# Two hypergraph convolutions with ReLU, layer normalisation and a normalised residual

A Trainium2 kernel in raw Bass, and a series of changes to it. Each change is traced through the code, then its result is given.

The kernel handles N items as a software pipeline: each engine runs the same sequence of slots, and the slot of item i also does early work for items i+1 and i+2 and late work for items i-1 and i-2. SyncE loads `x` and `adj` into two alternating buffers and stores the results; TensorE does the transposes and matmuls into PSUM banks; VectorE, ScalarE and GPSIMD split float32 values into high and low parts; VectorE and ScalarE also evacuate PSUM and compute the statistics. Two slots before item 0, with a `setup` step between them on TensorE, VectorE and ScalarE, fill the pipeline and prepare W1, W2 and gamma; the work on beta ends in the slot of item 0. All order between engines comes from counting semaphores, raised by the producing instruction and awaited at literal counts or at values computed by `ones_`, `tiles` and `loads`. Several PSUM banks carry more than one tensor in turn, for example `ys` for `w2_ps` and `y_ps`, and `qs` for `wcol_ps`, `beta_ps` and `q_ps`.

## The inputs

The reference program's inputs, by name, type and shape:

~~~text
x: float32 [32, 256, 256]
adj: float32 [32, 256, 256]
L0_gnn_W1: float32 [512, 256]
L0_gnn_b1: float32 [512]
L0_gnn_gamma: float32 [512]
L0_gnn_beta: float32 [512]
L0_gnn_W2: float32 [256, 512]
L0_gnn_b2: float32 [256]
~~~

## The kernel

This version passes the check below.

~~~python
from contextlib import ExitStack
import concourse.bass as bass
from concourse import mybir
ALU = mybir.AluOpType
ACT = mybir.ActivationFunctionType
F32 = mybir.dt.float32
F32R = mybir.dt.float32r
BF16 = mybir.dt.bfloat16
AX_X = mybir.AxisListType.X
P = 128
EPS = 1e-5
TINY = 1.1754944e-38
SUMS = 32
def hypergraph_resnorm_kernel(nc, x, adj, W1, b1, gamma, beta, W2, b2, out):
    N, C, DI = x.shape
    DH = W1.shape[0]
    DO = W2.shape[0]
    CT, ET, DT, HT_, OT = C // P, C // P, DI // P, DH // P, DO // P
    assert C == 2 * P and DI == DO == 2 * P and DH == 4 * P and N % 2 == 0 and N >= 12
    x_rows = x.rearrange("n (p t) d -> n p t d", t=CT)
    adj_rows = adj.rearrange("n (p t) e -> n p t e", t=CT)
    out_rows = out.rearrange("n (p t) d -> n p t d", t=CT)
    with ExitStack() as ctx:
        def sb(name, shape, dt=F32):
            return ctx.enter_context(nc.sbuf_tensor(name, shape, dt))
        def bank(name, shape):
            return ctx.enter_context(nc.psum_tensor(name, shape, F32))
        def sem(name):
            return ctx.enter_context(nc.semaphore(name))
        ident = sb("ident", [P, P])
        ident_b = sb("ident_b", [P, P], BF16)
        ones = sb("ones", [P, P])
        eps = sb("eps", [P, 1])
        w1_in = sb("w1_in", [P, HT_, DI])
        w2_in = sb("w2_in", [P, OT, DH])
        gamma_all = sb("gamma_all", [P, DH])
        beta_all = sb("beta_all", [P, DH])
        wrow_in = sb("wrow_in", [N, C])
        b1_all = sb("b1_all", [P, DH])
        b2_all = sb("b2_all", [P, DO])
        edge_w = sb("edge_w", [P, ET, N, 2], F32R)
        w1_hi = sb("w1_hi", [P, DT, DH], F32R)
        w1_lo = sb("w1_lo", [P, DT, DH], F32R)
        w2_g = sb("w2_g", [P, OT, DH])
        w2_part = sb("w2_part", [P, OT, DH // SUMS])
        w2_mean = sb("w2_mean", [P, OT])
        w2_shift = sb("w2_shift", [P, OT])
        w2_c = sb("w2_c", [P, OT, DH])
        w2_b = sb("w2_b", [P, OT, DH])
        beta_col = sb("beta_col", [P, OT])
        beta_rep = sb("beta_rep", [P, OT, P])
        w2_hi = sb("w2_hi", [P, HT_, DO], F32R)
        w2_lo = sb("w2_lo", [P, HT_, DO], F32R)
        beta_w2 = sb("beta_w2", [P, DO])
        x_in = [sb(f"x_in{j}", [P, CT, DI]) for j in range(2)]
        adj_in = [sb(f"adj_in{j}", [P, CT, C]) for j in range(2)]
        res = [sb(f"res{j}", [P, CT, DO]) for j in range(2)]
        t_sb = [sb(f"t_sb{j}", [P, CT, DO]) for j in range(2)]
        out_sb = [sb(f"out_sb{j}", [P, CT, DO]) for j in range(2)]
        a_hi = [sb(f"a_hi{j}", [P, CT, C], F32R) for j in range(2)]
        a_lo = [sb(f"a_lo{j}", [P, CT, C], F32R) for j in range(2)]
        node_inv = [sb(f"node_inv{j}", [P, CT]) for j in range(2)]
        h = sb("h", [P, CT, C], BF16)
        ht = sb("ht", [P, ET, C], F32R)
        edge_n = sb("edge_n", [P, ET])
        edge_n1 = sb("edge_n1", [P, ET])
        edge_inv = sb("edge_inv", [P, ET])
        edge_inv_hi = sb("edge_inv_hi", [P, ET], F32R)
        edge_inv_lo = sb("edge_inv_lo", [P, ET])
        hb_hi = sb("hb_hi", [P, ET, C + 2], F32R)
        hb_lo = sb("hb_lo", [P, ET, C], F32R)
        node_w = sb("node_w", [P, CT])
        node_w1 = sb("node_w1", [P, CT])
        node_r = sb("node_r", [P, CT])
        x_hi = sb("x_hi", [P, CT, DI], F32R)
        x_lo = sb("x_lo", [P, CT, DI], F32R)
        x2 = sb("x2", [P, CT, DO])
        p_hi = sb("p_hi", [P, DT, C], F32R)
        p_lo = sb("p_lo", [P, DT, C], F32R)
        v = sb("v", [P, CT, DH])
        r = sb("r", [P, CT, DH])
        st = sb("st", [P, 2 * CT, 6])
        mv = sb("mv", [P, 2 * CT, 2])
        sd = sb("sd", [P, 2 * CT])
        sd_inv = sb("sd_inv", [P, 2 * CT])
        newton_a = sb("newton_a", [P, 2 * CT])
        newton_b = sb("newton_b", [P, 2 * CT])
        rstd = sb("rstd", [P, 2 * CT])
        shift = sb("shift", [P, CT])
        spare = sb("spare", [P, 3])
        r_hi = sb("r_hi", [P, HT_, C], F32R)
        r_lo = sb("r_lo", [P, HT_, C], F32R)
        y = sb("y", [P, CT, DO])
        y_hi = sb("y_hi", [P, CT, DO], F32R)
        y_lo = sb("y_lo", [P, CT, DO], F32R)
        zr = [bank(f"zr{k}", [P, 512]) for k in range(2)]
        ys = [bank(f"ys{t}", [P, 512]) for t in range(2)]
        aps = bank("aps", [P, CT, 512])
        qs = bank("qs", [P, 512])
        ts = ctx.enter_context(nc.psum_tensor("ts", [P, 1024], BF16))
        z_ps = zr
        r_ps = [b[:, :].rearrange("p (k c) -> p k c", k=2) for b in zr]
        y_ps = [b[:, 0:DO] for b in ys]
        a_ps = aps[:, :, 0:C]
        d_ps = aps[:, :, C:C + 2]
        p_ps = aps[:, 0, :].rearrange("p (k c) -> p k c", k=DT)
        q_ps = qs[:, :].rearrange("p (t o) -> p t o", t=CT)
        t_ps = ts[:, 0:ET * C].rearrange("p (k c) -> p k c", k=ET)
        w1_ps = zr
        w2_ps = [b[:, :].rearrange("p (k o) -> p k o", k=2) for b in ys]
        wcol_ps = qs[:, DO:DO + ET * N].rearrange("p (k n) -> p k n", k=ET)
        beta_ps = qs[:, 0:DO]
        s_wrow = sem("s_edge_weights_loaded")
        s_w1 = sem("s_w1_loaded")
        s_w2 = sem("s_w2_loaded")
        s_gamma = sem("s_gamma_loaded")
        s_beta = sem("s_beta_loaded")
        s_b1 = sem("s_b1_loaded")
        s_b2 = sem("s_b2_loaded")
        s_zeroed = sem("s_zeroed")
        s_ones = sem("s_ones_made")
        s_const = sem("s_const_made")
        s_root = sem("s_root_taken")
        s_ewT = sem("s_edge_w_transposed")
        s_ewh = sem("s_edge_w_hi")
        s_ewl = sem("s_edge_w_lo")
        s_w1T = sem("s_w1_transposed")
        s_w1h = sem("s_w1_hi")
        s_w1l = sem("s_w1_lo")
        s_w2g = sem("s_w2_gamma")
        s_w2s = sem("s_w2_sums")
        s_w2c = sem("s_w2_centred")
        s_w2T = sem("s_w2_transposed")
        s_w2h = sem("s_w2_hi")
        s_w2l = sem("s_w2_lo")
        s_w2b = sem("s_w2_beta")
        s_bsum = sem("s_beta_sums")
        s_brep = sem("s_beta_rep")
        s_bT = sem("s_beta_w2_spread")
        s_bw2 = sem("s_beta_w2")
        x_loaded = [sem(f"x_loaded{j}") for j in range(2)]
        adj_loaded = [sem(f"adj_loaded{j}") for j in range(2)]
        out_stored = [sem(f"out_stored{j}") for j in range(2)]
        h_done = sem("h_done")
        edge_w_done = sem("edge_w_done")
        T_done = sem("T_done")
        A_tile = sem("A_tile")
        P_done = sem("P_done")
        Z_tile = sem("Z_tile")
        R_half = sem("R_half")
        Y_tile = sem("Y_tile")
        Q_done = sem("Q_done")
        ht_tile = sem("ht_tile")
        edge_n1_done = sem("edge_n1_done")
        edge_inv_done = sem("edge_inv_done")
        edge_hi_done = sem("edge_hi_done")
        edge_lo_done = sem("edge_lo_done")
        hb_hi_done = sem("hb_hi_done")
        hb_lo_done = sem("hb_lo_done")
        a_hi_tile = sem("a_hi_tile")
        a_lo_tile = sem("a_lo_tile")
        node_w_tile = sem("node_w_tile")
        node_w1_done = sem("node_w1_done")
        node_r_done = sem("node_r_done")
        node_inv_done = sem("node_inv_done")
        x_hi_done = sem("x_hi_done")
        x_lo_done = sem("x_lo_done")
        x2_done = sem("x2_done")
        res_done = sem("res_done")
        p_hi_done = sem("p_hi_done")
        p_lo_done = sem("p_lo_done")
        v_tile = sem("v_tile")
        r_tile = sem("r_tile")
        st1_tile = sem("st1_tile")
        r_hi_tile = sem("r_hi_tile")
        r_lo_tile = sem("r_lo_tile")
        y_tile = sem("y_tile")
        y_hi_tile = sem("y_hi_tile")
        y_lo_tile = sem("y_lo_tile")
        t_tile = sem("t_tile")
        st2_tile = sem("st2_tile")
        mv_done = sem("mv_done")
        sd_done = sem("sd_done")
        sd_inv_done = sem("sd_inv_done")
        newton_a_done = sem("newton_a_done")
        newton_b_done = sem("newton_b_done")
        rstd_done = sem("rstd_done")
        shift_done = sem("shift_done")
        out_tile = sem("out_tile")
        def known(m, j):
            return not isinstance(m, int) or 0 <= 2 * m + j < N
        def ones_(m, j):
            return 2 * m + (j + 1)
        def tiles(m, j, t):
            return 4 * m + (2 * j + t + 1)
        def loads(m, j):
            return 16 * m + 16 * (j // 2 + 1)
        def wait(eng, s, value):
            if not isinstance(value, int) or value > 0:
                eng.wait_ge(s, value)
        def run(eng, slot, setup=None, ahead=2):
            slot(-1, 0)
            if setup:
                setup()
            slot(-1, 1)
            for m in range(2):
                slot(m, 0)
                slot(m, 1)
            whole = (N - ahead) // 2
            with eng.Fori(2, whole) as m:
                slot(m, 0)
                slot(m, 1)
            for m in range(whole, N // 2):
                slot(m, 0)
                slot(m, 1)
            slot(N // 2, 0)
            slot(N // 2, 1)
        block = ctx.enter_context(nc.Block())
        @block.sync
        def _(sp):
            def load_x(m, j):
                if known(m, j):
                    sp.dma_start(x_in[j % 2][:, :, :], x_rows[2 * m + j]).then_inc(x_loaded[j % 2], 16)
            def load_adj(m, j):
                if known(m, j):
                    sp.dma_start(adj_in[j % 2][:, :, :], adj_rows[2 * m + j]).then_inc(adj_loaded[j % 2], 16)
            def rows(a):
                return a.rearrange("(a d) -> a d", a=1).broadcast_to([P, a.shape[0]])
            load_adj(0, 0)
            load_x(0, 0)
            sp.dma_start(w1_in[:, :, :], W1.rearrange("(k p) d -> p k d", p=P)).then_inc(s_w1, 16)
            sp.dma_start(wrow_in[:, :], adj[:, 0, :]).then_inc(s_wrow, 16)
            sp.dma_start(w2_in[:, :, :], W2.rearrange("(k p) h -> p k h", p=P)).then_inc(s_w2, 16)
            sp.dma_start(gamma_all[:, :], rows(gamma)).then_inc(s_gamma, 16)
            load_adj(0, 1)
            sp.dma_start(b2_all[:, :], rows(b2)).then_inc(s_b2, 16)
            sp.dma_start(b1_all[:, :], rows(b1)).then_inc(s_b1, 16)
            sp.dma_start(beta_all[:, :], rows(beta)).then_inc(s_beta, 16)
            load_x(0, 1)
            def slot(m, j):
                if known(m, j + 4) and known(m, j + 2):
                    wait(sp, h_done, ones_(m, j + 2))
                    load_adj(m, j + 4)
                if known(m, j + 3) and known(m, j + 1):
                    wait(sp, x_hi_done, ones_(m, j + 1))
                    wait(sp, x_lo_done, ones_(m, j + 1))
                    wait(sp, x2_done, ones_(m, j + 1))
                    load_x(m, j + 3)
                if known(m, j - 2):
                    wait(sp, out_tile, tiles(m, j - 2, 1))
                    sp.dma_start(out_rows[2 * m + (j - 2)], out_sb[j % 2][:, :, :]) \
                      .then_inc(out_stored[j % 2], 16)
            run(sp, slot, ahead=4)
            sp.wait_ge(out_stored[0], 16 * (N // 2))
            sp.wait_ge(out_stored[1], 16 * (N // 2))
        @block.tensor
        def _(pe):
            def transpose_h(m, j):
                wait(pe, h_done, ones_(m, j))
                wait(pe, ht_tile, tiles(m, j - 1, 1))
                for t in range(CT):
                    for k in range(ET):
                        ins = pe.transpose(t_ps[:, k, t * P:(t + 1) * P], h[:, t, k * P:(k + 1) * P],
                                           ident_b[:, :])
                ins.then_inc(T_done, 1)
            def build_a(m, j):
                wait(pe, hb_hi_done, ones_(m, j))
                wait(pe, hb_lo_done, ones_(m, j))
                wait(pe, edge_w_done, ones_(m, j))
                wait(pe, p_lo_done, ones_(m, j - 1))
                wait(pe, node_w_tile, tiles(m, j - 1, 1))
                for t in range(CT):
                    at = slice(t * P, (t + 1) * P)
                    for k in range(ET):
                        pe.matmul(aps[:, t, 0:C + 2], ht[:, k, at], hb_hi[:, k, :], start=(k == 0),
                                  stop=False)
                        ins = pe.matmul(a_ps[:, t, :], ht[:, k, at], hb_lo[:, k, :], start=False,
                                        stop=(k == ET - 1))
                    ins.then_inc(A_tile, 1)
            def aggregate_x(m, j):
                wait(pe, x_hi_done, ones_(m, j))
                wait(pe, x_lo_done, ones_(m, j))
                wait(pe, a_hi_tile, tiles(m, j, 1))
                wait(pe, a_lo_tile, tiles(m, j, 0))
                wait(pe, node_w_tile, tiles(m, j, 0))
                n = j % 2
                for k in range(DT):
                    at = slice(k * P, (k + 1) * P)
                    for t in range(CT):
                        for xx in (x_hi, x_lo):
                            pe.matmul(p_ps[:, k, :], xx[:, t, at], a_hi[n][:, t, :],
                                      start=(t == 0 and xx is x_hi), stop=False)
                    for t in range(CT):
                        if k == 0 and t == 1:
                            wait(pe, a_lo_tile, tiles(m, j, 1))
                        ins = pe.matmul(p_ps[:, k, :], x_hi[:, t, at], a_lo[n][:, t, :], start=False,
                                        stop=(t == CT - 1))
                ins.then_inc(P_done, 1)
            def hidden(m, j):
                wait(pe, p_hi_done, ones_(m, j))
                wait(pe, r_lo_tile, tiles(m, j - 1, 1))
                for t in range(CT):
                    at = slice(t * P, (t + 1) * P)
                    for k in range(DT):
                        for w in (w1_hi, w1_lo):
                            pe.matmul(z_ps[t][:, :], p_hi[:, k, at], w[:, k, :],
                                      start=(k == 0 and w is w1_hi), stop=False)
                    if t == 0:
                        wait(pe, p_lo_done, ones_(m, j))
                    for k in range(DT):
                        ins = pe.matmul(z_ps[t][:, :], p_lo[:, k, at], w1_hi[:, k, :], start=False,
                                        stop=(k == DT - 1))
                    ins.then_inc(Z_tile, 1)
            def transpose_r(m, j):
                wait(pe, v_tile, tiles(m, j, 1))
                for t in range(CT):
                    wait(pe, r_tile, tiles(m, j, t))
                    for k in range(HT_):
                        ins = pe.transpose(r_ps[k // 2][:, k % 2, t * P:(t + 1) * P],
                                           r[:, t, k * P:(k + 1) * P], ident[:, :])
                        if t == CT - 1 and k % 2:
                            ins.then_inc(R_half, 1)
            def project(m, j, t):
                wait(pe, y_tile, tiles(m, j - 1, t))
                at = slice(t * P, (t + 1) * P)
                for k in range(HT_):
                    if t == 0 and k % 2 == 0:
                        wait(pe, r_hi_tile, tiles(m, j, k // 2))
                    for w in (w2_hi, w2_lo):
                        pe.matmul(y_ps[t], r_hi[:, k, at], w[:, k, :],
                                  start=(k == 0 and w is w2_hi), stop=False)
                for k in range(HT_):
                    if t == 0 and k % 2 == 0:
                        wait(pe, r_lo_tile, tiles(m, j, k // 2))
                    ins = pe.matmul(y_ps[t], r_lo[:, k, at], w2_hi[:, k, :], start=False,
                                    stop=(k == HT_ - 1))
                ins.then_inc(Y_tile, 1)
            def aggregate_y(m, j):
                wait(pe, t_tile, tiles(m, j - 1, 1))
                wait(pe, y_hi_tile, tiles(m, j, 1))
                n = j % 2
                for t in range(CT):
                    at = slice(t * P, (t + 1) * P)
                    for k in range(CT):
                        for a in (a_hi, a_lo):
                            pe.matmul(q_ps[:, t, :], a[n][:, k, at], y_hi[:, k, :],
                                      start=(k == 0 and a is a_hi), stop=False)
                    if t == 0:
                        wait(pe, y_lo_tile, tiles(m, j, 1))
                    for k in range(CT):
                        ins = pe.matmul(q_ps[:, t, :], a_hi[n][:, k, at], y_lo[:, k, :], start=False,
                                        stop=(k == CT - 1))
                ins.then_inc(Q_done, 1)
            def setup():
                pe.wait_ge(s_wrow, 16)
                for k in range(ET):
                    ins = pe.transpose(wcol_ps[:, k, :], wrow_in[:, k * P:(k + 1) * P], ident[0:N, 0:N])
                ins.then_inc(s_ewT, 1)
                pe.wait_ge(s_w1, 16)
                for d in range(DT):
                    for k in range(HT_):
                        ins = pe.transpose(w1_ps[d][:, k * P:(k + 1) * P], w1_in[:, k, d * P:(d + 1) * P],
                                           ident[:, :])
                    ins.then_inc(s_w1T, 1)
                pe.wait_ge(s_ewl, 1)
            def setup_w2():
                pe.wait_ge(s_w2c, OT)
                for k in range(HT_):
                    for o in range(OT):
                        ins = pe.transpose(w2_ps[k // 2][:, k % 2, o * P:(o + 1) * P],
                                           w2_c[:, o, k * P:(k + 1) * P], ident[:, :])
                    if k % 2:
                        ins.then_inc(s_w2T, 1)
            def setup_beta():
                pe.wait_ge(s_brep, OT)
                for o in range(OT):
                    ins = pe.transpose(beta_ps[:, o * P:(o + 1) * P], beta_rep[:, o, :], ident[:, :])
                ins.then_inc(s_bT, 1)
            def slot(m, j):
                if known(m, j):
                    if isinstance(m, int) and 2 * m + j == 0:
                        pe.wait_ge(s_w1h, DT)
                        pe.wait_ge(s_w1l, DT)
                    hidden(m, j)
                if known(m, j - 1):
                    if isinstance(m, int) and 2 * m + j == 1:
                        pe.wait_ge(s_bw2, 1)
                    aggregate_y(m, j - 1)
                if known(m, j + 1):
                    build_a(m, j + 1)
                if known(m, j):
                    transpose_r(m, j)
                if known(m, j + 2):
                    transpose_h(m, j + 2)
                if known(m, j + 1):
                    aggregate_x(m, j + 1)
                if isinstance(m, int) and 2 * m + j == -1:
                    setup_w2()
                if isinstance(m, int) and 2 * m + j == 0:
                    pe.wait_ge(s_w2h, 2)
                    pe.wait_ge(s_w2l, 2)
                if known(m, j):
                    project(m, j, 0)
                if isinstance(m, int) and 2 * m + j == 0:
                    setup_beta()
                if known(m, j):
                    project(m, j, 1)
            pe.wait_ge(s_const, 3)
            run(pe, slot, setup)
        @block.vector
        def _(dve):
            def setup():
                dve.wait_ge(s_ewT, 1)
                dve.tensor_copy(edge_w[:, :, :, 0], wcol_ps).then_inc(s_ewh, 1)
                dve.wait_ge(s_ewh, 1)
                dve.tensor_tensor(edge_w[:, :, :, 1], wcol_ps, edge_w[:, :, :, 0].bitcast(F32),
                                  ALU.subtract).then_inc(s_ewl, 1)
                for d in range(DT):
                    dve.wait_ge(s_w1h, d + 1)
                    dve.tensor_tensor(w1_lo[:, d, :], w1_ps[d][:, :], w1_hi[:, d, :].bitcast(F32),
                                      ALU.subtract).then_inc(s_w1l, 1)
            def setup_w2_rows():
                dve.wait_ge(s_w2, 16)
                dve.wait_ge(s_gamma, 16)
                for o in range(OT):
                    dve.tensor_tensor(w2_g[:, o, :], w2_in[:, o, :], gamma_all[:, :],
                                      ALU.mult).then_inc(s_w2g, 1)
            def setup_w2_centre():
                dve.wait_ge(s_w2g, OT)
                dve.tensor_reduce(w2_part[:, :, :], w2_g[:, :, :].rearrange("p o (a b) -> p o a b", b=SUMS),
                                  AX_X, ALU.add).then_inc(s_w2s, 1)
                dve.wait_ge(s_w2s, 1)
                dve.tensor_reduce(w2_mean[:, :], w2_part[:, :, :], AX_X, ALU.add).then_inc(s_w2s, 1)
                dve.wait_ge(s_w2s, 2)
                dve.tensor_scalar(w2_shift[:, :], w2_mean[:, :], -1.0 / DH, None, ALU.mult).then_inc(s_w2s, 1)
                dve.wait_ge(s_w2s, 3)
                for o in range(OT):
                    dve.tensor_scalar(w2_c[:, o, :], w2_g[:, o, :], w2_shift[:, o:o + 1], None,
                                      ALU.add).then_inc(s_w2c, 1)
            def setup_w2():
                for k in range(2):
                    dve.wait_ge(s_w2h, k + 1)
                    dve.tensor_tensor(w2_lo[:, 2 * k:2 * k + 2, :], w2_ps[k],
                                      w2_hi[:, 2 * k:2 * k + 2, :].bitcast(F32),
                                      ALU.subtract).then_inc(s_w2l, 1)
            def setup_beta_row():
                dve.wait_ge(s_bT, 1)
                dve.tensor_copy(beta_w2[:, :], beta_ps).then_inc(s_bw2, 1)
            def conv1_out(m, j, t):
                if t == 0:
                    wait(dve, node_inv_done, ones_(m, j))
                    wait(dve, R_half, tiles(m, j - 1, 1))
                    if isinstance(m, int) and 2 * m + j == 0:
                        dve.wait_ge(s_b1, 16)
                wait(dve, r_tile, tiles(m, j - 1, t))
                wait(dve, Z_tile, tiles(m, j, t))
                dve.scalar_tensor_tensor(v[:, t, :], z_ps[t][:, :], node_inv[j % 2][:, t:t + 1],
                                         b1_all[:, :], ALU.mult, ALU.add).then_inc(v_tile, 1)
            def stats1(m, j, t):
                wait(dve, r_tile, tiles(m, j, t))
                wait(dve, mv_done, ones_(m, j - 1))
                dve.bn_stats(st[:, t, :], r[:, t, :]).then_inc(st1_tile, 1)
            def stats2(m, j, t):
                wait(dve, t_tile, tiles(m, j, t))
                wait(dve, mv_done, ones_(m, j + 1))
                dve.bn_stats(st[:, CT + t, :], t_sb[j % 2][:, t, :]).then_inc(st2_tile, 1)
            def columns(m, j):
                return (0 if known(m, j) else CT), (2 * CT if known(m, j - 2) else CT)
            def before_means(m, j):
                if known(m, j):
                    wait(dve, st1_tile, tiles(m, j, 1))
                if known(m, j - 2):
                    wait(dve, st2_tile, tiles(m, j - 2, 1))
                wait(dve, sd_done, ones_(m, j - 1))
                wait(dve, newton_a_done, ones_(m, j - 1))
                wait(dve, shift_done, ones_(m, j - 3))
            def means(m, j):
                a, b = columns(m, j)
                for c in range(a, b):
                    ins = dve.bn_aggr(mv[:, c, :], st[:, c, :])
                ins.then_inc(mv_done, 1)
            def invert(m, j):
                a, b = columns(m, j)
                wait(dve, sd_done, ones_(m, j))
                wait(dve, rstd_done, ones_(m, j - 1))
                dve.reciprocal(sd_inv[:, a:b], sd[:, a:b]).then_inc(sd_inv_done, 1)
            def newton1(m, j):
                a, b = columns(m, j)
                wait(dve, sd_inv_done, ones_(m, j))
                wait(dve, newton_b_done, ones_(m, j - 1))
                dve.scalar_tensor_tensor(newton_a[:, a:b], mv[:, a:b, 1], EPS, sd_inv[:, a:b],
                                         ALU.add, ALU.mult).then_inc(newton_a_done, 1)
            def newton2(m, j):
                a, b = columns(m, j)
                wait(dve, newton_a_done, ones_(m, j))
                wait(dve, rstd_done, ones_(m, j - 1))
                dve.scalar_tensor_tensor(newton_b[:, a:b], newton_a[:, a:b], -0.5, sd_inv[:, a:b],
                                         ALU.mult, ALU.mult).then_inc(newton_b_done, 1)
            def newton3(m, j):
                a, b = columns(m, j)
                wait(dve, newton_b_done, ones_(m, j))
                if known(m, j - 1):
                    wait(dve, y_tile, tiles(m, j - 1, 1))
                wait(dve, out_tile, tiles(m, j - 3, 1))
                dve.scalar_tensor_tensor(rstd[:, a:b], newton_b[:, a:b], 1.5, sd_inv[:, a:b],
                                         ALU.add, ALU.mult).then_inc(rstd_done, 1)
            def shifts(m, j):
                wait(dve, rstd_done, ones_(m, j))
                wait(dve, out_tile, tiles(m, j - 3, 1))
                dve.scalar_tensor_tensor(shift[:, :], mv[:, CT:, 0], -1.0, rstd[:, CT:],
                                         ALU.mult, ALU.mult).then_inc(shift_done, 1)
            def conv2_out(m, j, t):
                if t == 0:
                    wait(dve, Q_done, ones_(m, j))
                    wait(dve, res_done, ones_(m, j))
                wait(dve, out_tile, tiles(m, j - 2, t))
                dve.scalar_tensor_tensor(t_sb[j % 2][:, t, :], q_ps[:, t, :], node_inv[j % 2][:, t:t + 1],
                                         res[j % 2][:, t, :], ALU.mult, ALU.add).then_inc(t_tile, 1)
            def split_r(m, j, k):
                wait(dve, r_hi_tile, tiles(m, j, k))
                wait(dve, Y_tile, tiles(m, j - 1, 1))
                dve.tensor_tensor(r_lo[:, 2 * k:2 * k + 2, :], r_ps[k],
                                  r_hi[:, 2 * k:2 * k + 2, :].bitcast(F32), ALU.subtract).then_inc(r_lo_tile, 1)
            def split_a(m, j, t):
                wait(dve, a_hi_tile, tiles(m, j, t))
                if t == 0:
                    wait(dve, Q_done, ones_(m, j - 2))
                dve.tensor_tensor(a_lo[j % 2][:, t, :], a_ps[:, t, :], a_hi[j % 2][:, t, :].bitcast(F32),
                                  ALU.subtract).then_inc(a_lo_tile, 1)
            def project_out(m, j, t):
                if t == 0:
                    wait(dve, rstd_done, ones_(m, j))
                if isinstance(m, int) and 2 * m + j == 0:
                    dve.wait_ge(s_bw2, 1)
                wait(dve, Y_tile, tiles(m, j, t))
                wait(dve, y_lo_tile, tiles(m, j - 1, t))
                wait(dve, y_hi_tile, tiles(m, j - 1, t))
                dve.scalar_tensor_tensor(y[:, t, :], y_ps[t], rstd[:, t:t + 1], beta_w2[:, :],
                                         ALU.mult, ALU.add).then_inc(y_tile, 1)
            def node_weight(m, j, t):
                wait(dve, a_hi_tile, tiles(m, j, t))
                wait(dve, node_inv_done, ones_(m, j - 1))
                dve.tensor_reduce(node_w[:, t:t + 1], d_ps[:, t, :], AX_X, ALU.add).then_inc(node_w_tile, 1)
            def node_guard(m, j):
                wait(dve, node_w_tile, tiles(m, j, 1))
                dve.tensor_scalar(node_w1[:, :], node_w[:, :], TINY, None, ALU.max).then_inc(node_w1_done, 1)
            def node_recip(m, j):
                wait(dve, node_w1_done, ones_(m, j))
                dve.reciprocal(node_r[:, :], node_w1[:, :]).then_inc(node_r_done, 1)
            def node_inverse(m, j):
                wait(dve, node_r_done, ones_(m, j))
                wait(dve, t_tile, tiles(m, j - 2, 1))
                dve.scalar_tensor_tensor(node_inv[j % 2][:, :], node_w[:, :], 0.0, node_r[:, :],
                                         ALU.is_gt, ALU.mult).then_inc(node_inv_done, 1)
            def incidence(m, j):
                wait(dve, adj_loaded[j % 2], loads(m, j))
                wait(dve, T_done, ones_(m, j - 1))
                dve.tensor_scalar(h[:, :, :], adj_in[j % 2][:, :, :], 0.0, None,
                                  ALU.not_equal).then_inc(h_done, 1)
            def edge_weight(m, j):
                if isinstance(m, int) and 2 * m + j == 0:
                    dve.wait_ge(s_ewl, 1)
                wait(dve, A_tile, tiles(m, j - 1, 1))
                if isinstance(m, int):
                    w = edge_w[:, :, 2 * m + j, :]
                else:
                    w = edge_w[:, :, bass.ds(2 * m + j, 1), :].rearrange("p k n h -> p k (n h)")
                dve.tensor_scalar(hb_hi[:, :, C:C + 2], w.bitcast(F32), 1.0, None, ALU.mult) \
                   .then_inc(edge_w_done, 1)
            def edge_guard(m, j):
                wait(dve, ht_tile, tiles(m, j, 1))
                dve.tensor_scalar(edge_n1[:, :], edge_n[:, :], 1.0, None, ALU.max).then_inc(edge_n1_done, 1)
            def edge_recip(m, j):
                wait(dve, edge_n1_done, ones_(m, j))
                dve.reciprocal(edge_inv[:, :], edge_n1[:, :]).then_inc(edge_inv_done, 1)
            def edge_split(m, j):
                wait(dve, edge_inv_done, ones_(m, j))
                dve.tensor_tensor(edge_inv_hi[:, :], edge_inv[:, :], ones[:, 0:ET],
                                   ALU.mult).then_inc(edge_hi_done, 1)
                wait(dve, edge_hi_done, ones_(m, j))
                dve.tensor_tensor(edge_inv_lo[:, :], edge_inv[:, :], edge_inv_hi[:, :].bitcast(F32),
                                   ALU.subtract).then_inc(edge_lo_done, 1)
            def hb_low(m, j):
                wait(dve, edge_lo_done, ones_(m, j))
                wait(dve, A_tile, tiles(m, j - 1, 1))
                dve.tensor_tensor(hb_lo[:, :, :], ht[:, :, :].bitcast(F32),
                                   edge_inv_lo[:, :].unsqueeze(2).broadcast_to([P, ET, C]),
                                   ALU.mult).then_inc(hb_lo_done, 1)
            def split_p(m, j):
                wait(dve, p_hi_done, ones_(m, j))
                wait(dve, Z_tile, tiles(m, j - 1, 1))
                dve.tensor_tensor(p_lo[:, :, :], p_ps, p_hi[:, :, :].bitcast(F32),
                                  ALU.subtract).then_inc(p_lo_done, 1)
            def slot(m, j):
                i = 2 * m + j if isinstance(m, int) else None
                rows = known(m, j) or known(m, j - 2)
                k = 2 * m + j - N + 1 if i else 0
                if known(m, j + 1):
                    edge_weight(m, j + 1)
                if known(m, j + 2):
                    incidence(m, j + 2)
                if i == -1:
                    setup_w2_rows()
                if known(m, j):
                    conv1_out(m, j, 0)
                    conv1_out(m, j, 1)
                    stats1(m, j, 0)
                    stats1(m, j, 1)
                if known(m, j + 1):
                    split_a(m, j + 1, 0)
                    node_weight(m, j + 1, 0)
                    split_a(m, j + 1, 1)
                    node_weight(m, j + 1, 1)
                if i == -1:
                    setup_w2_centre()
                if rows:
                    before_means(m, j)
                last = known(m, j - 1) and not known(m, j)
                if known(m, j - 1) and not last:
                    conv2_out(m, j - 1, 0)
                elif rows:
                    dve.memset(spare[:, k:k + 1], 0.0)
                if rows:
                    means(m, j)
                if known(m, j):
                    split_r(m, j, 0)
                if rows:
                    invert(m, j)
                if known(m, j):
                    split_r(m, j, 1)
                if rows:
                    newton1(m, j)
                if known(m, j - 1) and not last:
                    conv2_out(m, j - 1, 1)
                if rows:
                    newton2(m, j)
                if known(m, j + 2):
                    edge_guard(m, j + 2)
                if known(m, j + 1):
                    node_guard(m, j + 1)
                if rows:
                    newton3(m, j)
                if known(m, j + 2):
                    edge_recip(m, j + 2)
                if i == -2:
                    edge_split(m, j + 2)
                    hb_low(m, j + 2)
                if known(m, j + 1):
                    node_recip(m, j + 1)
                if i == 0:
                    setup_beta_row()
                if known(m, j):
                    project_out(m, j, 0)
                if known(m, j + 1):
                    split_p(m, j + 1)
                if known(m, j):
                    project_out(m, j, 1)
                if known(m, j - 2):
                    shifts(m, j)
                if known(m, j + 1):
                    node_inverse(m, j + 1)
                if i == -1:
                    setup_w2()
                if last:
                    conv2_out(m, j - 1, 0)
                    conv2_out(m, j - 1, 1)
                if known(m, j - 1):
                    stats2(m, j - 1, 0)
                    stats2(m, j - 1, 1)
            run(dve, slot, setup)
        @block.scalar
        def _(act):
            def setup():
                for d in range(DT):
                    act.wait_ge(s_w1T, d + 1)
                    act.copy(w1_hi[:, d, :], w1_ps[d][:, :]).then_inc(s_w1h, 1)
            def setup_w2():
                for k in range(2):
                    act.wait_ge(s_w2T, k + 1)
                    act.copy(w2_hi[:, 2 * k:2 * k + 2, :], w2_ps[k]).then_inc(s_w2h, 1)
            def setup_beta():
                act.wait_ge(s_w2b, OT)
                for o in range(OT):
                    act.activation(w2_b[:, o, :], w2_b[:, o, :], ACT.Copy,
                                   accum_out=beta_col[:, o:o + 1]).then_inc(s_bsum, 1)
            def incidence(m, j, k):
                if k == 0:
                    wait(act, T_done, ones_(m, j))
                    wait(act, A_tile, tiles(m, j - 1, 1))
                    wait(act, hb_lo_done, ones_(m, j - 1))
                    wait(act, hb_hi_done, ones_(m, j - 1))
                    wait(act, edge_n1_done, ones_(m, j - 1))
                act.activation(ht[:, k, :], t_ps[:, k, :], ACT.Copy,
                               accum_out=edge_n[:, k:k + 1]).then_inc(ht_tile, 1)
            def y_high(m, j, t):
                wait(act, y_tile, tiles(m, j, t))
                wait(act, Q_done, ones_(m, j - 1))
                act.copy(y_hi[:, t, :], y[:, t, :]).then_inc(y_hi_tile, 1)
            def relu(m, j, t):
                wait(act, v_tile, tiles(m, j, t))
                wait(act, R_half, tiles(m, j - 1, 1))
                wait(act, st1_tile, tiles(m, j - 1, t))
                act.activation(r[:, t, :], v[:, t, :], ACT.Relu).then_inc(r_tile, 1)
            def r_high(m, j, k):
                wait(act, R_half, tiles(m, j, k))
                wait(act, Y_tile, tiles(m, j - 1, 1))
                act.copy(r_hi[:, 2 * k:2 * k + 2, :], r_ps[k]).then_inc(r_hi_tile, 1)
            def deviations(m, j):
                a, b = (0 if known(m, j) else CT), (2 * CT if known(m, j - 2) else CT)
                wait(act, mv_done, ones_(m, j))
                wait(act, sd_inv_done, ones_(m, j - 1))
                act.activation(sd[:, a:b], mv[:, a:b, 1], ACT.Sqrt, bias=eps[:, 0:1]).then_inc(sd_done, 1)
            def a_high(m, j, t):
                wait(act, A_tile, tiles(m, j, t))
                if t == 0:
                    wait(act, Q_done, ones_(m, j - 2))
                act.copy(a_hi[j % 2][:, t, :], a_ps[:, t, :]).then_inc(a_hi_tile, 1)
            def p_high(m, j):
                wait(act, P_done, ones_(m, j))
                wait(act, Z_tile, tiles(m, j - 1, 1))
                act.copy(p_hi[:, :, :], p_ps).then_inc(p_hi_done, 1)
            def normalise(m, j, t):
                if t == 0:
                    wait(act, shift_done, ones_(m, j))
                    wait(act, out_stored[j % 2], loads(m, j - 2))
                act.activation(out_sb[j % 2][:, t, :], t_sb[j % 2][:, t, :], ACT.Identity,
                               bias=shift[:, t:t + 1], scale=rstd[:, CT + t:CT + t + 1]).then_inc(out_tile, 1)
            def x_high(m, j):
                wait(act, x_loaded[j % 2], loads(m, j))
                wait(act, P_done, ones_(m, j - 1))
                act.copy(x_hi[:, :, :], x_in[j % 2][:, :, :]).then_inc(x_hi_done, 1)
            def double(m, j):
                wait(act, x_loaded[j % 2], loads(m, j))
                wait(act, res_done, ones_(m, j - 1))
                act.activation(x2[:, :, :], x_in[j % 2][:, :, :], ACT.Copy, scale=2.0).then_inc(x2_done, 1)
            def slot(m, j):
                if known(m, j):
                    relu(m, j, 0)
                i = 2 * m + j if isinstance(m, int) else None
                if known(m, j + 1) and i != -1:
                    x_high(m, j + 1)
                if known(m, j):
                    relu(m, j, 1)
                if known(m, j + 1):
                    a_high(m, j + 1, 0)
                    a_high(m, j + 1, 1)
                if known(m, j):
                    r_high(m, j, 0)
                    r_high(m, j, 1)
                if known(m, j) or known(m, j - 2):
                    deviations(m, j)
                if known(m, j + 2):
                    incidence(m, j + 2, 0)
                    incidence(m, j + 2, 1)
                if known(m, j + 1):
                    p_high(m, j + 1)
                if i == -2:
                    x_high(m, j + 2)
                if i == -1:
                    setup_w2()
                    setup_beta()
                if known(m, j + 1):
                    double(m, j + 1)
                if known(m, j):
                    y_high(m, j, 0)
                    y_high(m, j, 1)
                if known(m, j - 2):
                    normalise(m, j - 2, 0)
                    normalise(m, j - 2, 1)
            act.wait_ge(s_const, 3)
            act.activation(sd[:, :], ones[:, 0:2 * CT], ACT.Sqrt, bias=eps[:, 0:1]).then_inc(s_root, 1)
            act.wait_ge(s_root, 1)
            run(act, slot, setup)
        @block.gpsimd
        def _(pool):
            def setup_beta():
                pool.wait_ge(s_w2, 16)
                pool.wait_ge(s_beta, 16)
                for o in range(OT):
                    pool.tensor_tensor(w2_b[:, o, :], w2_in[:, o, :], beta_all[:, :],
                                       ALU.mult).then_inc(s_w2b, 1)
            def setup_beta_rep():
                pool.wait_ge(s_bsum, 2)
                for o in range(OT):
                    pool.tensor_scalar(beta_rep[:, o, :], ones[:, :], beta_col[:, o:o + 1], 1.0,
                                       ALU.mult, ALU.mult).then_inc(s_brep, 1)
            def y_low(m, j, t):
                wait(pool, y_hi_tile, tiles(m, j, t))
                wait(pool, y_tile, tiles(m, j, t))
                wait(pool, Q_done, ones_(m, j - 1))
                pool.tensor_tensor(y_lo[:, t, :], y[:, t, :], y_hi[:, t, :].bitcast(F32),
                                   ALU.subtract).then_inc(y_lo_tile, 1)
            def hb_high(m, j):
                wait(pool, edge_inv_done, ones_(m, j))
                wait(pool, ht_tile, tiles(m, j, 1))
                wait(pool, A_tile, tiles(m, j - 1, 1))
                pool.tensor_tensor(hb_hi[:, :, 0:C], ht[:, :, :].bitcast(F32),
                                   edge_inv[:, :].unsqueeze(2).broadcast_to([P, ET, C]),
                                   ALU.mult).then_inc(hb_hi_done, 1)
            def edge_split(m, j):
                wait(pool, edge_inv_done, ones_(m, j))
                pool.tensor_tensor(edge_inv_hi[:, :], edge_inv[:, :], ones[:, 0:ET],
                                   ALU.mult).then_inc(edge_hi_done, 1)
                wait(pool, edge_hi_done, ones_(m, j))
                pool.tensor_tensor(edge_inv_lo[:, :], edge_inv[:, :], edge_inv_hi[:, :].bitcast(F32),
                                   ALU.subtract).then_inc(edge_lo_done, 1)
            def hb_low(m, j):
                wait(pool, edge_lo_done, ones_(m, j))
                wait(pool, A_tile, tiles(m, j - 1, 1))
                pool.tensor_tensor(hb_lo[:, :, :], ht[:, :, :].bitcast(F32),
                                   edge_inv_lo[:, :].unsqueeze(2).broadcast_to([P, ET, C]),
                                   ALU.mult).then_inc(hb_lo_done, 1)
            def x_low(m, j):
                wait(pool, x_hi_done, ones_(m, j))
                wait(pool, x_loaded[j % 2], loads(m, j))
                wait(pool, P_done, ones_(m, j - 1))
                pool.tensor_tensor(x_lo[:, :, :], x_in[j % 2][:, :, :], x_hi[:, :, :].bitcast(F32),
                                   ALU.subtract).then_inc(x_lo_done, 1)
            def residual(m, j):
                if isinstance(m, int) and 2 * m + j == 0:
                    pool.wait_ge(s_b2, 16)
                wait(pool, x2_done, ones_(m, j))
                wait(pool, t_tile, tiles(m, j - 2, 1))
                pool.tensor_tensor(res[j % 2][:, :, :], x2[:, :, :],
                                   b2_all[:, :].unsqueeze(1).broadcast_to([P, CT, DO]),
                                   ALU.add).then_inc(res_done, 1)
            def slot(m, j):
                i = 2 * m + j if isinstance(m, int) else None
                if known(m, j + 1) and i != -1:
                    hb_low(m, j + 1)
                    x_low(m, j + 1)
                if i == -1:
                    setup_beta()
                if i == 0:
                    setup_beta_rep()
                if known(m, j):
                    residual(m, j)
                if known(m, j + 2):
                    hb_high(m, j + 2)
                if i == -2:
                    x_low(m, j + 2)
                elif known(m, j + 2):
                    edge_split(m, j + 2)
                if known(m, j):
                    y_low(m, j, 0)
                    y_low(m, j, 1)
            pool.memset(ident[:, :], 0.0).then_inc(s_zeroed, 1)
            pool.memset(ones[:, :], 1.0).then_inc(s_ones, 1)
            pool.wait_ge(s_zeroed, 1)
            pool.affine_select(out=ident[:, :], in_=ident[:, :], compare_op=ALU.not_equal, fill=1.0,
                               base=0, pattern=[[-1, P]], channel_multiplier=1).then_inc(s_const, 1)
            pool.memset(eps[:, :], EPS).then_inc(s_const, 1)
            pool.wait_ge(s_const, 2)
            pool.wait_ge(s_ones, 1)
            pool.tensor_copy(ident_b[:, :], ident[:, :]).then_inc(s_const, 1)
            run(pool, slot)
_INS = ["x", "adj", "L0_gnn_W1", "L0_gnn_b1", "L0_gnn_gamma", "L0_gnn_beta", "L0_gnn_W2", "L0_gnn_b2"]
def kernel(**inputs):
    import numpy as _np
    import concourse.bacc as _bacc
    from concourse import mybir as _mybir
    from concourse.bass_utils import run_bass_kernel_spmd as _run
    nc = _bacc.Bacc("TRN2", target_bir_lowering=False, num_devices=1)
    arrays, args = {}, []
    for name in _INS:
        a = _np.ascontiguousarray(inputs[name])
        arrays[f"in_{name}_dram"] = a
        args.append(nc.dram_tensor(f"in_{name}_dram", a.shape, _mybir.dt.from_np(a.dtype),
                                   kind="ExternalInput").ap())
    shape = arrays["in_x_dram"].shape
    args.append(nc.dram_tensor("out_0_dram", shape, _mybir.dt.from_np(_np.dtype("float32")),
                               kind="ExternalOutput").ap())
    hypergraph_resnorm_kernel(nc, *args)
    r = _run(nc, [arrays], core_ids=[0])
    return r.results[0]["out_0_dram"]
~~~

## The check

Each version is built for the chip and then run in the instruction-level simulator with its race detector on. The run must end, and the outputs must be finite and agree with the reference within bounds. A version can fail by a data race (a PSUM bank conflict among them), a semaphore race, a deadlock, NaN or inf, wrong values, a read of memory that it has not written, or a refusal by the build. The simulator fills memory that was never written with NaN and refuses most reads of bytes that still belong to an earlier tile.

## Change 1, to the kernel above

~~~diff
--- before.py
+++ after.py
@@ -10,7 +10,6 @@
 P = 128
 EPS = 1e-5
 TINY = 1.1754944e-38
-SUMS = 32
 def hypergraph_resnorm_kernel(nc, x, adj, W1, b1, gamma, beta, W2, b2, out):
     N, C, DI = x.shape
     DH = W1.shape[0]
@@ -42,8 +41,8 @@
         w1_hi = sb("w1_hi", [P, DT, DH], F32R)
         w1_lo = sb("w1_lo", [P, DT, DH], F32R)
         w2_g = sb("w2_g", [P, OT, DH])
-        w2_part = sb("w2_part", [P, OT, DH // SUMS])
-        w2_mean = sb("w2_mean", [P, OT])
+        w2_sum = sb("w2_sum", [P, OT])
+        w2_spare = sb("w2_spare", [P, DH])
         w2_shift = sb("w2_shift", [P, OT])
         w2_c = sb("w2_c", [P, OT, DH])
         w2_b = sb("w2_b", [P, OT, DH])
@@ -129,6 +128,7 @@
         s_w1l = sem("s_w1_lo")
         s_w2g = sem("s_w2_gamma")
         s_w2s = sem("s_w2_sums")
+        s_w2m = sem("s_w2_means")
         s_w2c = sem("s_w2_centred")
         s_w2T = sem("s_w2_transposed")
         s_w2h = sem("s_w2_hi")
@@ -415,25 +415,15 @@
                 dve.wait_ge(s_ewh, 1)
                 dve.tensor_tensor(edge_w[:, :, :, 1], wcol_ps, edge_w[:, :, :, 0].bitcast(F32),
                                   ALU.subtract).then_inc(s_ewl, 1)
+                edge_weight(0, 0)
                 for d in range(DT):
                     dve.wait_ge(s_w1h, d + 1)
                     dve.tensor_tensor(w1_lo[:, d, :], w1_ps[d][:, :], w1_hi[:, d, :].bitcast(F32),
                                       ALU.subtract).then_inc(s_w1l, 1)
-            def setup_w2_rows():
-                dve.wait_ge(s_w2, 16)
-                dve.wait_ge(s_gamma, 16)
-                for o in range(OT):
-                    dve.tensor_tensor(w2_g[:, o, :], w2_in[:, o, :], gamma_all[:, :],
-                                      ALU.mult).then_inc(s_w2g, 1)
             def setup_w2_centre():
-                dve.wait_ge(s_w2g, OT)
-                dve.tensor_reduce(w2_part[:, :, :], w2_g[:, :, :].rearrange("p o (a b) -> p o a b", b=SUMS),
-                                  AX_X, ALU.add).then_inc(s_w2s, 1)
-                dve.wait_ge(s_w2s, 1)
-                dve.tensor_reduce(w2_mean[:, :], w2_part[:, :, :], AX_X, ALU.add).then_inc(s_w2s, 1)
-                dve.wait_ge(s_w2s, 2)
-                dve.tensor_scalar(w2_shift[:, :], w2_mean[:, :], -1.0 / DH, None, ALU.mult).then_inc(s_w2s, 1)
-                dve.wait_ge(s_w2s, 3)
+                dve.wait_ge(s_w2s, OT)
+                dve.tensor_scalar(w2_shift[:, :], w2_sum[:, :], -1.0 / DH, None, ALU.mult).then_inc(s_w2m, 1)
+                dve.wait_ge(s_w2m, 1)
                 for o in range(OT):
                     dve.tensor_scalar(w2_c[:, o, :], w2_g[:, o, :], w2_shift[:, o:o + 1], None,
                                       ALU.add).then_inc(s_w2c, 1)
@@ -595,15 +585,16 @@
                 i = 2 * m + j if isinstance(m, int) else None
                 rows = known(m, j) or known(m, j - 2)
                 k = 2 * m + j - N + 1 if i else 0
-                if known(m, j + 1):
+                if known(m, j + 1) and i != -1:
                     edge_weight(m, j + 1)
                 if known(m, j + 2):
                     incidence(m, j + 2)
-                if i == -1:
-                    setup_w2_rows()
                 if known(m, j):
                     conv1_out(m, j, 0)
                     conv1_out(m, j, 1)
+                if i == 0:
+                    setup_w2()
+                if known(m, j):
                     stats1(m, j, 0)
                     stats1(m, j, 1)
                 if known(m, j + 1):
@@ -611,8 +602,6 @@
                     node_weight(m, j + 1, 0)
                     split_a(m, j + 1, 1)
                     node_weight(m, j + 1, 1)
-                if i == -1:
-                    setup_w2_centre()
                 if rows:
                     before_means(m, j)
                 last = known(m, j - 1) and not known(m, j)
@@ -647,6 +636,8 @@
                     hb_low(m, j + 2)
                 if known(m, j + 1):
                     node_recip(m, j + 1)
+                if i == -1:
+                    setup_w2_centre()
                 if i == 0:
                     setup_beta_row()
                 if known(m, j):
@@ -659,8 +650,6 @@
                     shifts(m, j)
                 if known(m, j + 1):
                     node_inverse(m, j + 1)
-                if i == -1:
-                    setup_w2()
                 if last:
                     conv2_out(m, j - 1, 0)
                     conv2_out(m, j - 1, 1)
@@ -674,6 +663,12 @@
                 for d in range(DT):
                     act.wait_ge(s_w1T, d + 1)
                     act.copy(w1_hi[:, d, :], w1_ps[d][:, :]).then_inc(s_w1h, 1)
+            def setup_w2_rows():
+                act.wait_ge(s_w2g, OT)
+                for o in range(OT):
+                    act.activation(w2_spare[:, :], w2_g[:, o, :], ACT.Copy,
+                                   accum_out=w2_sum[:, o:o + 1]).then_inc(s_w2s, 1)
+                    act.wait_ge(s_w2s, o + 1)
             def setup_w2():
                 for k in range(2):
                     act.wait_ge(s_w2T, k + 1)
@@ -744,6 +739,8 @@
                 if known(m, j + 1):
                     a_high(m, j + 1, 0)
                     a_high(m, j + 1, 1)
+                if i == 0:
+                    setup_w2()
                 if known(m, j):
                     r_high(m, j, 0)
                     r_high(m, j, 1)
@@ -752,12 +749,13 @@
                 if known(m, j + 2):
                     incidence(m, j + 2, 0)
                     incidence(m, j + 2, 1)
+                if i == -1:
+                    setup_w2_rows()
                 if known(m, j + 1):
                     p_high(m, j + 1)
                 if i == -2:
                     x_high(m, j + 2)
                 if i == -1:
-                    setup_w2()
                     setup_beta()
                 if known(m, j + 1):
                     double(m, j + 1)
@@ -773,8 +771,13 @@
             run(act, slot, setup)
         @block.gpsimd
         def _(pool):
+            def setup_w2():
+                pool.wait_ge(s_w2, 16)
+                pool.wait_ge(s_gamma, 16)
+                for o in range(OT):
+                    pool.tensor_tensor(w2_g[:, o, :], w2_in[:, o, :], gamma_all[:, :],
+                                       ALU.mult).then_inc(s_w2g, 1)
             def setup_beta():
-                pool.wait_ge(s_w2, 16)
                 pool.wait_ge(s_beta, 16)
                 for o in range(OT):
                     pool.tensor_tensor(w2_b[:, o, :], w2_in[:, o, :], beta_all[:, :],
@@ -830,6 +833,7 @@
                     hb_low(m, j + 1)
                     x_low(m, j + 1)
                 if i == -1:
+                    setup_w2()
                     setup_beta()
                 if i == 0:
                     setup_beta_rep()
~~~

The change moves the `w2_g` products to GPSIMD and their row sums to ScalarE, calls `edge_weight(0, 0)` in the vector `setup`, and runs the vector and scalar `setup_w2` in the slot of item 0. Two things are to be checked: whether every wait around the moved `setup_w2` calls can be met in each engine's order, and whether `w2_sum` is complete when `setup_w2_centre` reads it.

On TensorE `setup_w2` closes slot -1. Its wait for `s_w2c` at `OT` = 2 is served by VectorE's `setup_w2_centre`, also in slot -1. In slot 0 ScalarE copies `w2_hi` after both `a_high` calls of item 1, which need `A_tile` 3 and 4 from `build_a`. That call needs `edge_w_done` 2, and VectorE issues `edge_weight` for item 1 at the head of slot 0, ahead of its own `setup_w2`. `edge_weight(0, 0)` supplies `edge_w_done` 1 once, since `i != -1` drops the old call. So `s_w2T`, `s_w2h` and `s_w2l` each reach 2 in turn, and TensorE passes to `project`.

GPSIMD's `setup_w2` waits only for loads and raises `s_w2g` twice; it opens GPSIMD's slot -1, behind a slot -2 that needs nothing of slot -1. ScalarE waits for both, then writes one column of `w2_sum` per activation, each with an increment of `s_w2s`; `act.wait_ge(s_w2s, o + 1)` separates the two writes of `w2_spare`. The Trainium skill's PSUM page states that an increment attached to the producing instruction fires on its completion. VectorE waits for 2, so both columns are there.

Verdict: it passes the check.

Result: the version passed the check.

## Change 2, on top of change 1

~~~diff
--- before.py
+++ after.py
@@ -9,6 +9,7 @@
 AX_X = mybir.AxisListType.X
 P = 128
 EPS = 1e-5
+SUMS = 32
 TINY = 1.1754944e-38
 def hypergraph_resnorm_kernel(nc, x, adj, W1, b1, gamma, beta, W2, b2, out):
     N, C, DI = x.shape
@@ -41,8 +42,8 @@
         w1_hi = sb("w1_hi", [P, DT, DH], F32R)
         w1_lo = sb("w1_lo", [P, DT, DH], F32R)
         w2_g = sb("w2_g", [P, OT, DH])
+        w2_part = sb("w2_part", [P, OT, DH // SUMS])
         w2_sum = sb("w2_sum", [P, OT])
-        w2_spare = sb("w2_spare", [P, DH])
         w2_shift = sb("w2_shift", [P, OT])
         w2_c = sb("w2_c", [P, OT, DH])
         w2_b = sb("w2_b", [P, OT, DH])
@@ -227,9 +228,9 @@
             def rows(a):
                 return a.rearrange("(a d) -> a d", a=1).broadcast_to([P, a.shape[0]])
             load_adj(0, 0)
+            sp.dma_start(wrow_in[:, :], adj[:, 0, :]).then_inc(s_wrow, 16)
             load_x(0, 0)
             sp.dma_start(w1_in[:, :, :], W1.rearrange("(k p) d -> p k d", p=P)).then_inc(s_w1, 16)
-            sp.dma_start(wrow_in[:, :], adj[:, 0, :]).then_inc(s_wrow, 16)
             sp.dma_start(w2_in[:, :, :], W2.rearrange("(k p) h -> p k h", p=P)).then_inc(s_w2, 16)
             sp.dma_start(gamma_all[:, :], rows(gamma)).then_inc(s_gamma, 16)
             load_adj(0, 1)
@@ -351,11 +352,15 @@
                         ins = pe.matmul(q_ps[:, t, :], a_hi[n][:, k, at], y_lo[:, k, :], start=False,
                                         stop=(k == CT - 1))
                 ins.then_inc(Q_done, 1)
+            def warm_up(times):
+                for _ in range(times):
+                    pe.transpose(y_ps[0][:, 0:P], ident[:, :], ident[:, :])
             def setup():
                 pe.wait_ge(s_wrow, 16)
                 for k in range(ET):
                     ins = pe.transpose(wcol_ps[:, k, :], wrow_in[:, k * P:(k + 1) * P], ident[0:N, 0:N])
                 ins.then_inc(s_ewT, 1)
+                warm_up(4)
                 pe.wait_ge(s_w1, 16)
                 for d in range(DT):
                     for k in range(HT_):
@@ -382,6 +387,8 @@
                         pe.wait_ge(s_w1h, DT)
                         pe.wait_ge(s_w1l, DT)
                     hidden(m, j)
+                if isinstance(m, int) and 2 * m + j == 0:
+                    setup_w2()
                 if known(m, j - 1):
                     if isinstance(m, int) and 2 * m + j == 1:
                         pe.wait_ge(s_bw2, 1)
@@ -394,15 +401,13 @@
                     transpose_h(m, j + 2)
                 if known(m, j + 1):
                     aggregate_x(m, j + 1)
-                if isinstance(m, int) and 2 * m + j == -1:
-                    setup_w2()
+                if isinstance(m, int) and 2 * m + j == 0:
+                    setup_beta()
                 if isinstance(m, int) and 2 * m + j == 0:
                     pe.wait_ge(s_w2h, 2)
                     pe.wait_ge(s_w2l, 2)
                 if known(m, j):
                     project(m, j, 0)
-                if isinstance(m, int) and 2 * m + j == 0:
-                    setup_beta()
                 if known(m, j):
                     project(m, j, 1)
             pe.wait_ge(s_const, 3)
@@ -420,8 +425,14 @@
                     dve.wait_ge(s_w1h, d + 1)
                     dve.tensor_tensor(w1_lo[:, d, :], w1_ps[d][:, :], w1_hi[:, d, :].bitcast(F32),
                                       ALU.subtract).then_inc(s_w1l, 1)
+            def setup_w2_sums():
+                dve.wait_ge(s_w2g, OT)
+                dve.tensor_reduce(w2_part[:, :, :], w2_g[:, :, :].rearrange("p o (a b) -> p o a b", b=SUMS),
+                                  AX_X, ALU.add).then_inc(s_w2s, 1)
             def setup_w2_centre():
-                dve.wait_ge(s_w2s, OT)
+                dve.wait_ge(s_w2s, 1)
+                dve.tensor_reduce(w2_sum[:, :], w2_part[:, :, :], AX_X, ALU.add).then_inc(s_w2s, 1)
+                dve.wait_ge(s_w2s, 2)
                 dve.tensor_scalar(w2_shift[:, :], w2_sum[:, :], -1.0 / DH, None, ALU.mult).then_inc(s_w2m, 1)
                 dve.wait_ge(s_w2m, 1)
                 for o in range(OT):
@@ -592,16 +603,18 @@
                 if known(m, j):
                     conv1_out(m, j, 0)
                     conv1_out(m, j, 1)
-                if i == 0:
-                    setup_w2()
                 if known(m, j):
                     stats1(m, j, 0)
-                    stats1(m, j, 1)
+                    if i != 0:
+                        stats1(m, j, 1)
                 if known(m, j + 1):
                     split_a(m, j + 1, 0)
                     node_weight(m, j + 1, 0)
                     split_a(m, j + 1, 1)
                     node_weight(m, j + 1, 1)
+                if i == 0:
+                    setup_w2()
+                    stats1(m, j, 1)
                 if rows:
                     before_means(m, j)
                 last = known(m, j - 1) and not known(m, j)
@@ -617,6 +630,8 @@
                     invert(m, j)
                 if known(m, j):
                     split_r(m, j, 1)
+                if i == 0:
+                    setup_beta_row()
                 if rows:
                     newton1(m, j)
                 if known(m, j - 1) and not last:
@@ -637,13 +652,13 @@
                 if known(m, j + 1):
                     node_recip(m, j + 1)
                 if i == -1:
+                    setup_w2_sums()
+                if known(m, j):
+                    project_out(m, j, 0)
+                if known(m, j + 1):
+                    split_p(m, j + 1)
+                if i == -1:
                     setup_w2_centre()
-                if i == 0:
-                    setup_beta_row()
-                if known(m, j):
-                    project_out(m, j, 0)
-                if known(m, j + 1):
-                    split_p(m, j + 1)
                 if known(m, j):
                     project_out(m, j, 1)
                 if known(m, j - 2):
@@ -663,12 +678,6 @@
                 for d in range(DT):
                     act.wait_ge(s_w1T, d + 1)
                     act.copy(w1_hi[:, d, :], w1_ps[d][:, :]).then_inc(s_w1h, 1)
-            def setup_w2_rows():
-                act.wait_ge(s_w2g, OT)
-                for o in range(OT):
-                    act.activation(w2_spare[:, :], w2_g[:, o, :], ACT.Copy,
-                                   accum_out=w2_sum[:, o:o + 1]).then_inc(s_w2s, 1)
-                    act.wait_ge(s_w2s, o + 1)
             def setup_w2():
                 for k in range(2):
                     act.wait_ge(s_w2T, k + 1)
@@ -749,8 +758,6 @@
                 if known(m, j + 2):
                     incidence(m, j + 2, 0)
                     incidence(m, j + 2, 1)
-                if i == -1:
-                    setup_w2_rows()
                 if known(m, j + 1):
                     p_high(m, j + 1)
                 if i == -2:
~~~

The change returns the `w2_g` row sums to VectorE in two steps, adds `warm_up` transposes into `y_ps[0]`, and reorders the W2 and beta setup and one load. Two things are to be checked: whether the new places of `setup_w2`, `setup_beta` and `setup_beta_row` leave no circular wait, and whether the `warm_up` writes touch no PSUM data that is still to be read.

In slot -1 VectorE issues `setup_w2_centre` behind `split_p`, whose input comes from `aggregate_x` of the same slot. `s_w2c` therefore reaches 2 without any TensorE call of slot 0, where TensorE waits for it between `hidden` and `build_a`. ScalarE's `setup_w2` follows the `a_high` pair fed by that `build_a`; VectorE's follows `split_a`, fed by those `a_high` calls. TensorE's `aggregate_x` then needs `a_lo_tile` 4 and `node_w_tile` 3, both issued before VectorE's `setup_w2`. `setup_beta` needs `s_brep` 2, which GPSIMD derives from `s_bsum` 2 of slot -1. VectorE reaches `setup_beta_row` only after both `split_r` calls, so `project` finds its inputs issued. No wait points forward into its own chain.

`warm_up(4)` writes columns 0 to 127 of `ys[0]`. The first reader there is ScalarE's `setup_w2`, behind `s_w2T` 1, raised after four transposes that rewrite all 512 columns. The Trainium skill's TensorE page states that matmuls complete in program order, so the `warm_up` writes have ended by then, and the bank held nothing earlier.

Verdict: it passes the check.

Result: the version passed the check.

## Change 3, on top of change 2

~~~diff
--- before.py
+++ after.py
@@ -352,15 +352,11 @@
                         ins = pe.matmul(q_ps[:, t, :], a_hi[n][:, k, at], y_lo[:, k, :], start=False,
                                         stop=(k == CT - 1))
                 ins.then_inc(Q_done, 1)
-            def warm_up(times):
-                for _ in range(times):
-                    pe.transpose(y_ps[0][:, 0:P], ident[:, :], ident[:, :])
             def setup():
                 pe.wait_ge(s_wrow, 16)
                 for k in range(ET):
                     ins = pe.transpose(wcol_ps[:, k, :], wrow_in[:, k * P:(k + 1) * P], ident[0:N, 0:N])
                 ins.then_inc(s_ewT, 1)
-                warm_up(4)
                 pe.wait_ge(s_w1, 16)
                 for d in range(DT):
                     for k in range(HT_):
@@ -387,8 +383,6 @@
                         pe.wait_ge(s_w1h, DT)
                         pe.wait_ge(s_w1l, DT)
                     hidden(m, j)
-                if isinstance(m, int) and 2 * m + j == 0:
-                    setup_w2()
                 if known(m, j - 1):
                     if isinstance(m, int) and 2 * m + j == 1:
                         pe.wait_ge(s_bw2, 1)
@@ -401,13 +395,15 @@
                     transpose_h(m, j + 2)
                 if known(m, j + 1):
                     aggregate_x(m, j + 1)
-                if isinstance(m, int) and 2 * m + j == 0:
-                    setup_beta()
+                if isinstance(m, int) and 2 * m + j == -1:
+                    setup_w2()
                 if isinstance(m, int) and 2 * m + j == 0:
                     pe.wait_ge(s_w2h, 2)
                     pe.wait_ge(s_w2l, 2)
                 if known(m, j):
                     project(m, j, 0)
+                if isinstance(m, int) and 2 * m + j == 0:
+                    setup_beta()
                 if known(m, j):
                     project(m, j, 1)
             pe.wait_ge(s_const, 3)
~~~

The change removes `warm_up` and, on TensorE alone, moves `setup_w2` to the end of the slot before item 0 and `setup_beta` between the two `project` calls. Two things are to be checked: whether `s_w2c` can reach `OT` without anything TensorE issues after `setup_w2`, and whether `project(m, j, 0)` can finish while VectorE waits for `s_bT` in `setup_beta_row`.

TensorE's slot -1 now runs `build_a` for item 0, `transpose_h` for item 1, `aggregate_x` for item 0, then `setup_w2`. VectorE writes `w2_c` twice in its slot -1. Ahead of that stand `split_a` and `node_weight`, fed by `build_a`; `edge_guard`, which needs `ht_tile` 4 from `transpose_h` through ScalarE's `incidence`; `setup_w2_sums`, fed by GPSIMD; and `split_p`, fed by `aggregate_x` through `p_high`. Every TensorE call in that list precedes `setup_w2`, so `s_w2c` reaches `OT` = 2.

In slot 0 VectorE stops in `setup_beta_row` until `s_bT` is 1. `project(m, j, 0)` needs `s_w2h` 2, `s_w2l` 2, `r_hi_tile` 2 and `r_lo_tile` 2. VectorE issued `setup_w2` and both `split_r` calls before it stopped, and the `y_tile` wait has a negative value and is skipped. TensorE thus goes on to `setup_beta`, whose `s_brep` 2 comes from GPSIMD, and `s_bT` rises.

The deleted transposes carried no increment, and `setup_w2` fills both `ys` banks itself.

Verdict: it passes the check.

Result: the version passed the check.

## Change 4, on top of change 2

~~~diff
--- before.py
+++ after.py
@@ -360,7 +360,7 @@
                 for k in range(ET):
                     ins = pe.transpose(wcol_ps[:, k, :], wrow_in[:, k * P:(k + 1) * P], ident[0:N, 0:N])
                 ins.then_inc(s_ewT, 1)
-                warm_up(4)
+                warm_up(9)
                 pe.wait_ge(s_w1, 16)
                 for d in range(DT):
                     for k in range(HT_):
@@ -411,6 +411,7 @@
                 if known(m, j):
                     project(m, j, 1)
             pe.wait_ge(s_const, 3)
+            warm_up(10)
             run(pe, slot, setup)
         @block.vector
         def _(dve):
~~~

The change raises the `warm_up` count in the TensorE `setup` from 4 to 9 and adds ten such transposes before `run`. Two things are to be checked: whether `ident` is complete when the first `warm_up` reads it, and whether no engine accesses the bank of `y_ps[0]` between the `warm_up` writes and the transposes of `setup_w2`.

`pe.wait_ge(s_const, 3)` stands directly before the new `warm_up(10)`. Exactly three instructions raise `s_const`: the `affine_select` that finishes `ident`, the `memset` of `eps`, and the copy into `ident_b`. A value of 3 needs all of them, and the `affine_select` itself follows the zeroing of `ident` through `pool.wait_ge(s_zeroed, 1)`. No later line writes `ident`. The first `warm_up` reads a finished identity.

All 19 transposes write columns 0 to 127 of `ys[0]`. Only `y_ps[0]` and `w2_ps[0]` lie in that bank. Until `setup_w2` TensorE's other writes go to `qs`, `zr`, `ts` and `aps`. The readers of the bank are ScalarE's `setup_w2` behind `s_w2T` 1, VectorE's `setup_w2` behind `s_w2h` 1, and `project_out` behind `Y_tile`.

`s_w2T` first rises on the fourth transpose of `setup_w2`. TensorE completes these instructions in program order, so all 19 writes are over before ScalarE opens the bank, and no engine comes in between.

Verdict: it passes the check.

Result: the version passed the check.

## Change 5, on top of change 2

~~~diff
--- before.py
+++ after.py
@@ -354,13 +354,13 @@
                 ins.then_inc(Q_done, 1)
             def warm_up(times):
                 for _ in range(times):
-                    pe.transpose(y_ps[0][:, 0:P], ident[:, :], ident[:, :])
+                    pe.transpose(beta_ps[:, 0:P], ident[:, :], ident[:, :])
             def setup():
                 pe.wait_ge(s_wrow, 16)
                 for k in range(ET):
                     ins = pe.transpose(wcol_ps[:, k, :], wrow_in[:, k * P:(k + 1) * P], ident[0:N, 0:N])
                 ins.then_inc(s_ewT, 1)
-                warm_up(4)
+                warm_up(6)
                 pe.wait_ge(s_w1, 16)
                 for d in range(DT):
                     for k in range(HT_):
@@ -411,6 +411,7 @@
                 if known(m, j):
                     project(m, j, 1)
             pe.wait_ge(s_const, 3)
+            warm_up(9)
             run(pe, slot, setup)
         @block.vector
         def _(dve):
~~~

The change points the `warm_up` transposes at `beta_ps` instead of `y_ps[0]`, raises their count in `setup` to six, and adds nine before `run`. Two things are to be checked: whether the `warm_up` writes after `s_ewT` are kept apart from VectorE's reads of `wcol_ps` in bank `qs`, and whether `setup_beta` rewrites all of `beta_ps` before `setup_beta_row` reads it.

`beta_ps` is `qs[:, 0:DO]` and `wcol_ps` is `qs[:, DO:DO + ET * N]`: both lie in the 512 float32 columns of `qs`, one 2 KiB bank. In `setup` the last transpose into `wcol_ps` raises `s_ewT`, and `warm_up(6)` follows with no wait, writing columns 0 to 127 on all 128 partitions. VectorE's `dve.wait_ge(s_ewT, 1)` then releases `tensor_copy(edge_w[:, :, :, 0], wcol_ps)`, which reads from column 256 on. That wait covers the `wcol_ps` transposes and nothing issued after them. After raising `s_ewT`, TensorE first waits for VectorE at `pe.wait_ge(s_ewl, 1)`, behind all six writes.

Disjoint columns do not help. The Trainium skill's PSUM page states that two engines touching one bank in the same 32-partition quadrant at once collide, whichever columns they use. The nine transposes before `run` precede `s_ewT` and are covered.

`setup_beta` writes two blocks of 128 columns, all 256 of `beta_ps`, before `s_bT` releases `setup_beta_row`, so the values there are right. The six writes and the `tensor_copy` remain unordered in bank `qs`, a data race.

Verdict: it fails with a data race.

Result: the version failed with a data race.

~~~text
PsumBankConflict: PSUM bank conflict (core 0): DVE READ(qs) and the earlier PE WRITE(qs) both use PSUM bank 6, partitions 0-31, and nothing orders them: the earlier instruction is PE instruction #21 and engine DVE is only synchronized with PE instructions through #15. Two engines may not access one 2048-byte PSUM bank within the same 32-partition quadrant at the same time, reads included and whether or not their bytes overlap (here partitions 0-127 on PE and 0-127 on DVE): the bank is one single-ported RAM per partition and the hardware does not arbitrate. On trn2 the NEFF runs to completion and NRT reports TRAINIUM_NC_ERROR_TYPE_PSUM_COLLISION (NRT_EXEC_COMPLETED_WITH_ERR, code 1004), a colliding read can return corrupted data and a colliding Activation or DVE write is mostly dropped; measured for every pairing of a PE write, an Activation read or write and a DVE read or write in one block, clean across quadrants and across banks. Order the two with a semaphore wait, or put them on different banks. (neuron-cc's scheduler fences such pairs, in a pass concourse does not run; Tile serializes the accesses to each PSUM bank.)
[cut]
~~~

## Change 6, on top of change 2

~~~diff
--- before.py
+++ after.py
@@ -360,7 +360,7 @@
                 for k in range(ET):
                     ins = pe.transpose(wcol_ps[:, k, :], wrow_in[:, k * P:(k + 1) * P], ident[0:N, 0:N])
                 ins.then_inc(s_ewT, 1)
-                warm_up(4)
+                warm_up(6)
                 pe.wait_ge(s_w1, 16)
                 for d in range(DT):
                     for k in range(HT_):
@@ -411,6 +411,7 @@
                 if known(m, j):
                     project(m, j, 1)
             pe.wait_ge(s_const, 3)
+            warm_up(9)
             run(pe, slot, setup)
         @block.vector
         def _(dve):
~~~

The change raises the `warm_up` count in the TensorE `setup` from 4 to 6 and adds nine such transposes after the wait on `s_const`, before `run`. Two things are to be checked: whether `setup_w2` overwrites everything `warm_up` leaves in `y_ps[0]` before `w2_ps` is read, and whether the wait on `s_const` covers the writes of `ident`.

Each of the 15 transposes writes `y_ps[0][:, 0:P]`, columns 0 to 127 of `ys[0]`. `setup_w2` puts its blocks for k = 0 and k = 1 in the same bank: `k % 2` selects a half of 256 columns and `o` a block of 128 within it, so four transposes fill all 512 columns. The block k = 0, o = 0 covers exactly what `warm_up` left. A transpose replaces what its output columns hold, as `transpose_r` needs when it writes over the sums of `hidden` in `zr`.

The increment of `s_w2T` sits on the fourth of these, and ScalarE reads `w2_ps[0]` only at `s_w2T` 1. TensorE finishes its matmuls and transposes in program order, so `warm_up` is over and overwritten by then. VectorE's read follows through `s_w2h`.

`s_const` receives three increments: from the `affine_select` into `ident`, from the `memset` of `eps`, and from the copy into `ident_b`. TensorE waits for 3, hence for all three, before the first of the nine new transposes reads `ident`.

Verdict: it passes the check.

Result: the version passed the check.
